# A change to a kernel

A Trainium2 kernel in raw Bass. Each change is traced through the code before it is run; then its result is given, and at the end why.

## The inputs

From the reference program:

~~~python
kernel_name = 'mk_adj_preln_d4_adj_r2_82f669'
~~~

The reference program's inputs, by name, type and shape:

~~~text
x: float32 [8, 1024, 128]
adj: int32 [8, 1024, 1024]
L0_gnn_W: float32 [256, 128]
L0_gnn_b: float32 [128]
L1_gnn_W: float32 [128, 128]
L1_gnn_a: float32 [256, 1]
L2_gnn_W: float32 [128, 128]
L2_gnn_b: float32 [128]
L2_gnn_a: float32 [4, 64]
L3_gnn_W: float32 [128, 128]
L3_gnn_a: float32 [256, 1]
~~~

## The kernel

This version passes the check below. Parts that the changes do not touch are left out, as marked.

~~~python
from contextlib import ExitStack
import concourse.bass as bass
from concourse import mybir
P = 128
F32 = mybir.dt.float32
BF16 = mybir.dt.bfloat16
I32 = mybir.dt.int32
U32 = mybir.dt.uint32
ALU = mybir.AluOpType
ACT = mybir.ActivationFunctionType
AX = mybir.AxisListType
S = 25
EPS = 1e-5
SLOPE = 0.2
RSQRT_SEED = 0x5F3759DF
STEEP = 2.0 ** 100
class Chain:
    def __init__(self, eng, sem):
        self.eng, self.sem, self.n = eng, sem, 0
    def __call__(self, ins):
        self.n += 1
        return ins.then_inc(self.sem, 1)
    def settle(self, n=None):
        self.eng.wait_ge(self.sem, self.n if n is None else n)
    def restart(self):
        self.settle()
        self.eng.sem_clear(self.sem)
        self.n = 0
def graph_layers(nc, x, adj, w0, b0, w1, a1, w2, b2, a2, w3, a3, out):
    B, N, C = x.shape
    T = N // P
    HEADS = [0, 1, a2.shape[0], 1]
    HM = max(HEADS)
    G0 = [0, 0, 1, 1 + HM]
    NG = sum(HEADS)
    GROUPS = [0, 1, 2, 1]
    A0 = [0, 0, T, 3 * T]
    NA = 4 * T
    QUAD = 4
    Q = N // QUAD
    KV = 8 * ((S + 7) // 8)
    SLOTS = 3
    ROWS = N + 1
    CH = 2
    TC = T // CH
    assert C == P and N % P == 0 and T == 8 and HM == 4 and B % 2 == 0
    H0_TURNS = (3, 4, 5)
    H0_PRODUCTS = 6
    def width(layer):
        return C // HEADS[layer] + 1
    def second_group(layer, i):
        if layer != 2 or not -1 <= i < T - 1:
            return []
        return [(HM // 2 + q // T, q % T) for q in range(2 * i + 3 if i >= 0 else 0, min(2 * i + 5, 2 * T))]
    ALONE = T // 2
    def shared(k, t):
        return k != G0[2] or t < ALONE
    def rough_count(k, t):
        return k * T - (k > G0[2]) * (T - ALONE) + t + 1
    NR = rough_count(NG - 1, T - 1)
    LISTS = {
        (1, -1): (3, 2), (1, 2): (4, 3), (1, 6): (5, 4), (2, 3): (6, 5), (2, 10): (7, 6), (3, -2): (None, 7),
        (3, 2): (8, None), (3, 4): (9, 8), (3, 6): (10, 9),
    }
    MAXIMA = {(1, 4): 0, (2, -3): 1, (2, -2): 2, (2, 9): 3, (3, -3): 4, (3, 1): 5, (3, 5): 6}
    TURNS = {(1, 0): 4, (1, 2): 5, (1, 5): 6, (1, 7): 7, (3, 1): 8, (3, 3): 9, (3, 5): 10, (3, 7): 11}
    CODES = {(1, -1): 3, (1, 2): 4, (1, 6): 5, (2, 3): 6, (2, 10): 7, (3, 2): 8, (3, 4): 9, (3, 6): 10}
    HALF_NORMS = ((1, 6), (2, 12))
    EARLY = 3
    def ahead(b, t, more2):
        return [(b + 1 + t // T, t % T)] if t < T or more2 else []
    table = nc.dram_tensor("h0_table", (B * ROWS, C), F32).ap()
    table_v = table.rearrange("(b r) c -> b r c", r=ROWS)
    x_v = x.rearrange("b (t p) c -> b p t c", p=P)
    out_v = out.rearrange("b (t p) c -> b p t c", p=P)
    adj_v = adj.rearrange("b (t p) n -> b t p n", p=P)
    with ExitStack() as ctx:
        def sb(name, shape, dt=F32):
            return ctx.enter_context(nc.sbuf_tensor(name, shape, dt))
        def ps(name, shape, dt=F32):
            return ctx.enter_context(nc.psum_tensor(name, shape, dt))
        def sem(name):
            return ctx.enter_context(nc.semaphore(name))
        ident = sb("ident", [P, P])
        ident_bf = sb("ident_bf", [P, P], BF16)
        ones = sb("ones", [P, P])
        quad_bits = sb("quad_bits", [P, P // QUAD], BF16)
        code_base = sb("code_base", [P, Q])
        bit_of = sb("bit_of", [P, QUAD], I32)
        place = sb("place", [P, QUAD])
        first_row = sb("first_row", [P, 1])
        w0_sb = sb("w0_sb", [P, 2, C])
        b0_row = sb("b0_row", [1, C])
        wr = [None] + [sb(f"wr{l}", [P, C + 3 * HEADS[l]]) for l in (1, 2, 3)]
        wa1 = [None] + [sb(f"wa1_{l}", [P, HEADS[l], P]) for l in (1, 2, 3)]
        b2_all = sb("b2_all", [P, C + 3 * HM])
        b2_col = sb("b2_col", [P, 1])
        adj_in = sb("adj_in", [P, N], I32)
        adj_bf = sb("adj_bf", [P, N], BF16)
        mask_next = sb("mask_next", [P, T, N], BF16)
        mask = sb("mask", [P, T, N], BF16)
        edges = sb("edges", [P, HM, T, N], BF16)
        codes = sb("codes", [P, Q])
        top = sb("top", [P, KV])
        top_near = sb("top_near", [P, KV])
        top_int = sb("top_int", [P, KV], I32)
        quad_up = sb("quad_up", [P, KV], I32)
        bits = sb("bits", [P, KV, QUAD], I32)
        near = sb("near", [P, KV * QUAD])
        index = sb("index", [P, T, KV], U32)
        idle = sb("idle", [1, 2])
        gathered = sb("gathered", [P, SLOTS, S * C])
        agg = sb("agg", [P, T, C])
        x_next = sb("x_next", [P, T, C])
        xc = sb("xc", [P, T, C])
        h = sb("h", [P, T, C])
        hT = sb("hT", [P, N])
        stats = sb("stats", [P, T, 6])
        meanvar_one = sb("meanvar_one", [P, T, 2])
        meanvar = sb("meanvar", [P, B, T, 2])
        var = sb("var", [P, B, T])
        root = sb("root", [P, B, T])
        rstd = sb("rstd", [P, B, T])
        shift = sb("shift", [P, B, T])
        wh = sb("wh", [P, T, C + 3 * HM])
        top_s2 = sb("top_s2", [P, HM])
        top_row = sb("top_row", [HM, 1])
        top_diag = sb("top_diag", [HM, HM])
        top_all = sb("top_all", [P, HM])
        s2_rel = sb("s2_rel", [P, T * HM])
        t_all = sb("t_all", [P, T * HM])
        t_neg = sb("t_neg", [P, T * HM])
        t_pos = sb("t_pos", [P, T * HM])
        s2_steep = sb("s2_steep", [P, T * HM])
        f1 = sb("f1", [P, T * HM])
        f2 = sb("f2", [P, T * HM])
        f2n = sb("f2n", [P, T * HM])
        e1 = sb("e1", [P, T * HM])
        e2 = sb("e2", [P, T * HM])
        cols = sb("cols", [P, T * 2 * (C + HM)])
        part = sb("part", [P, 3, T * 2 * (C + HM)], BF16)
        npart = sb("npart", [P, 3, T * (C + HM)], BF16)
        second = sb("second", [P, 2, C + 1])
        rden = sb("rden", [P, 2, HM // 2])
        aggT = cols[:, N:2 * N]
        numer = cols[:, 0:2 * (C + 1)].rearrange("p (k c) -> p k c", k=2)
        y = cols[:, 4 * C:6 * C].rearrange("p (k c) -> p k c", k=2)
        y_neg = cols[:, 6 * C:8 * C].rearrange("p (k c) -> p k c", k=2)
        room = edges[:, :, :, :].bitcast(F32).rearrange("p h t n -> p (h t n)")
        x_all = room[:, 0:B * T * C].rearrange("p (b t c) -> p b t c", b=B, t=T)
        h_all = room[:, B * T * C:2 * B * T * C].rearrange("p (b t c) -> p b t c", b=B, t=T)
        b2_row = aggT[0:1, 2 * P:2 * P + C + 3 * HM]
        w_turned = (hT[:, C:2 * C], hT[:, 2 * C:3 * C])
        ps_mask = ps("ps_mask", [P, T, P], BF16)
        ps_x = ps("ps_x", [P, 2, 512])
        ps_s = ps("ps_s", [P, 2, 512])
        ps_acc = ps("ps_acc", [P, 2, 512])
        ps_small = ps("ps_small", [P, 512])
        ps_code = ps_small[:, 512 - Q:512]
        ps_w = [ps_acc[:, 0, :], ps_acc[:, 1, :]]
        ps_wa = [ps_s[:, 0, :], ps_acc[:, 0, :], ps_acc[:, 1, :]]
        def s1_row(g):
            return (ps_s, ps_x)[g % 2][:, :, :]
        weights_in = sem("weights_in")
        consts_ready = sem("consts_ready")
        diag_ready = sem("diag_ready")
        wprep_ps = sem("wprep_ps")
        wprep_sb = sem("wprep_sb")
        weights_ready = sem("weights_ready")
        all_loaded = [sem("all_loaded0"), sem("all_loaded1")]
        x_loaded = sem("x_loaded")
        h0_loaded = sem("h0_loaded")
        table_stored = sem("table_stored")
        rows_stored = sem("rows_stored")
        adj_loaded = sem("adj_loaded")
        gather_done = [sem(f"gather_done{k}") for k in range(SLOTS)]
        chain_done = sem("chain_done")
        adj_cast = sem("adj_cast")
        mask_ps = sem("mask_ps")
        mask_next_ready = sem("mask_next_ready")
        mask_ready = sem("mask_ready")
        codes_ps = sem("codes_ps")
        codes_used = sem("codes_used")
        index_ready = sem("index_ready")
        idle_done = sem("idle_done")
        gather_free = sem("gather_free")
        norm_ready = sem("norm_ready")
        h_ready = sem("h_ready")
        turned_ps = sem("turned_ps")
        turned_sb = sem("turned_sb")
        sage_ps = sem("sage_ps")
        sage_used = sem("sage_used")
        wh_ps = sem("wh_ps")
        wh_sb = sem("wh_sb")
        s1_ps = sem("s1_ps")
        top_ready = sem("top_ready")
        top_turned = sem("top_turned")
        top_diag_ready = sem("top_diag_ready")
        top_spread = sem("top_spread")
        exp_in_ready = sem("exp_in_ready")
        exp_ready = sem("exp_ready")
        steep_ready = sem("steep_ready")
        cols_ready = sem("cols_ready")
        hi_ready = sem("hi_ready")
        rest_ready = sem("rest_ready")
        mid_ready = sem("mid_ready")
        lo_ready = sem("lo_ready")
        nparts_ready = sem("nparts_ready")
        rough_ready = sem("rough_ready")
        edges_ready = sem("edges_ready")
        acc_ready = sem("acc_ready")
        second_ready = sem("second_ready")
        acc_used = sem("acc_used")
        y_neg_ready = sem("y_neg_ready")
        elu_ready = sem("elu_ready")
        x_done = sem("x_done")
        block = ctx.enter_context(nc.Block())
        @block.sync
        def _(sp):
            def load(dst, src):
                sp.dma_start(dst, src, allow_slow_non_contiguous=True).then_inc(weights_in, 16)
            def load_adj(b, t):
                if not (isinstance(b, int) and b * T + t == 0):
                    sp.wait_ge(adj_cast, b * T + t)
                sp.dma_start(adj_in[:, :], adj_v[b, t]).then_inc(adj_loaded, 16)
            def table_rows(b):
                return table_v[b, 0:N, :].rearrange("(t p) c -> p t c", p=P)
            def turn(b, more, more2):
                if more:
                    for t in range(EARLY + 3, T + EARLY + 3):
                        if t == T + EARLY - 1:
                            sp.wait_ge(turned_ps, 10 * (b + 1))
                            sp.dma_start(h[:, :, :], table_rows(b + 1)).then_inc(h0_loaded, 16)
                        for at in ahead(b, t, more2):
                            load_adj(*at)
                        if t == EARLY + 3:
                            sp.wait_ge(sage_used, 2 * b + 2)
                            sp.dma_start(x_next[:, :, :], x_v[b + 1]).then_inc(x_loaded, 16)
                for half in range(2):
                    ts = slice(half * T // 2, (half + 1) * T // 2)
                    sp.wait_ge(x_done, 2 * b + half + 1)
                    sp.dma_start(out_v[b][:, ts, :], xc[:, ts, :]).then_inc(rows_stored, 16)
# ... lines 243 to 264 left out
            D = C // HM
# ... lines 266 to 282 left out
        def _(pool):
# ... lines 284 to 299 left out
            with pool.Fori(0, B) as b:
                for t in range(T):
# ... lines 302 to 307 left out
                    for k in range(S):
                        nc.gpsimd.indirect_dma_start(
                            out=gathered[:, t % SLOTS, k * C:(k + 1) * C], out_offset=None, in_=table,
                            in_offset=bass.IndirectOffsetOnAxis(ap=index[:, t, k:k + 1], axis=0),
                        ).then_inc(gather_done[t % SLOTS], 16)
        @block.vector
        def _(dve):
            step = Chain(dve, chain_done)
            def row_stats(src, t):
                step(nc.vector.bn_stats(out=stats[:, t, :], in_=src[:, t, :]))
            def invert(bs, ts=slice(0, T)):
                v, r, q = var[:, bs, ts], rstd[:, bs, ts], root[:, bs, ts]
                step(nc.vector.tensor_scalar(v, meanvar[:, bs, ts, 1], EPS, None, ALU.add))
                step.settle()
                step(nc.vector.tensor_scalar(q.bitcast(I32), v.bitcast(I32), 1, None, ALU.logical_shift_right))
                step.settle()
                step(nc.vector.tensor_scalar(r.bitcast(I32), q.bitcast(I32), -1.0, float(RSQRT_SEED),
# ... lines 325 to 337 left out
            def norm(tiles):
                step.settle()
                for t in tiles:
                    step(nc.vector.bn_aggr(out=meanvar[:, 0, t, :], in_=stats[:, t, :]))
                step.settle()
                invert(slice(0, 1), slice(tiles[0], tiles[-1] + 1))
# ... lines 344 to 357 left out
            def list_parts(quads_of, neighbours_of):
                pairs = []
                step.settle()
                if neighbours_of:
                    b, t = neighbours_of
                    dve.wait_ge(codes_used, b * T + t + 1)
                    step(nc.vector.tensor_scalar(quad_up[:, :], top_int[:, :], 4, None, ALU.logical_shift_right))
                    up_done = step.n
                    step(nc.vector.tensor_tensor(
# ... lines 367 to 395 left out
            def next_rows():
                step.settle()
                step(nc.vector.tensor_scalar(first_row[:, :], first_row[:, :], float(ROWS), None, ALU.add))
                step.settle()
            def take_maximum(b, t):
                of_slot = len(range(t % SLOTS, T, SLOTS))
                dve.wait_ge(gather_done[t % SLOTS], b * (16 * S * of_slot) + 16 * S * (t // SLOTS + 1))
                nc.vector.tensor_reduce(agg[:, t, :], gathered[:, t % SLOTS, :].rearrange("p (k c) -> p c k", k=S),
                                        AX.X, ALU.max).then_inc(gather_free, 1)
            def beside(b, layer, i, more2):
                if (layer, i) in MAXIMA:
                    take_maximum(b + 1, MAXIMA[layer, i])
                if (layer, i) in LISTS:
                    quads_of, neighbours_of = ([] if t is None else ahead(b, t, more2) for t in LISTS[layer, i])
                    if LISTS[layer, i][1] == T and neighbours_of:
                        next_rows()
                    if quads_of or neighbours_of:
                        list_parts(*(at[0] if at else None for at in (quads_of, neighbours_of)))
            def attention(b, layer, more, more2):
                H, D1 = HEADS[layer], width(layer)
                D = D1 - 1
                HT = T * H
# ... lines 418 to 421 left out
                def small(tile):
                    return tile[:, 0:HT].rearrange("p (t h) -> p t h", h=H)
                def mark_edges(g, tiles):
                    k = G0[layer] + g
                    for t in tiles:
                        dve.wait_ge(rough_ready, b * NR + rough_count(k, t if shared(k, t) else ALONE - 1))
                        if shared(k, t):
                            ins = nc.vector.tensor_tensor(edges[:, g, t, :], edges[:, g, t, :], mask[:, t, :], ALU.min)
                        else:
                            ins = nc.vector.scalar_tensor_tensor(
                                out=edges[:, g, t, :], in0=s1_row(k).rearrange("p a n -> p (a n)"),
                                scalar=minus_s2[:, t, g:g + 1], in1=mask[:, t, :],
                                op0=ALU.is_gt, op1=ALU.mult)
                        ins.then_inc(edges_ready, 1)
# ... lines 436 to 446 left out
                nc.vector.tensor_reduce(top_s2[:, 0:H], s2.rearrange("p t h -> p h t"), AX.X, ALU.max)\
                  .then_inc(top_ready, 1)
                nc.vector.tensor_scalar(small(s2_steep), minus_s2, -STEEP, None, ALU.mult).then_inc(steep_ready, 1)
                dve.wait_ge(top_turned, m + 1)
                step(nc.vector.tensor_reduce(top_row[0:H, :], ps_small[0:H, 0:P], AX.X, ALU.max))
                step.settle()
                nc.vector.tensor_scalar(top_diag[0:H, 0:H], ident[0:H, 0:H], top_row[0:H, 0:1], None, ALU.mult)\
                  .then_inc(top_diag_ready, 1)
                dve.wait_ge(top_spread, m + 1)
# ... lines 456 to 460 left out
                step.settle()
                nc.vector.tensor_scalar(t_neg[:, 0:HT], t_all[:, 0:HT], 0.0, None, ALU.min).then_inc(exp_in_ready, 1)
                nc.vector.tensor_scalar(t_pos[:, 0:HT], t_all[:, 0:HT], 0.0, None, ALU.max).then_inc(exp_in_ready, 1)
                dve.wait_ge(exp_ready, 2 * m + 1)
                step(nc.vector.tensor_scalar(f2n[:, 0:HT], f2[:, 0:HT], -1.0, None, ALU.mult))
                step.settle()
                cv = cols[:, 0:HT * 2 * D1].rearrange("p (t h s d) -> p t h s d", h=H, s=2, d=D1)
                whv = wh[:, :, 0:C].rearrange("p t (h d) -> p t h d", d=D)
                W = TC * H * 2 * D1
# ... lines 470 to 489 left out
                for c in range(CH):
# ... lines 491 to 495 left out
                    nc.vector.tensor_scalar(
                        npart[:, :, c * W // 2:(c + 1) * W // 2].rearrange("p k (q d) -> p k q d", d=D1),
                        part[:, :, c * W:(c + 1) * W].rearrange("p k (q s d) -> p k q s d", s=2, d=D1)[:, :, :, 1, :],
                        -1.0, None, ALU.mult).then_inc(nparts_ready, 1)
                mark_edges(0, range(int(layer == 2), T))
                HG = H // GROUPS[layer]
                for g in range(1, HG):
                    mark_edges(g, range(T))
                for i in range(GROUPS[layer] * T):
                    t, g0 = i % T, i // T * HG
                    if (layer, i) in HALF_NORMS:
# ... lines 507 to 533 left out
                    if layer == 1:
# ... lines 535 to 538 left out
                        step.settle()
                        nc.vector.tensor_scalar(y_neg[:, :, :], y[:, :, :], 0.0, None, ALU.min)\
                          .then_inc(y_neg_ready, 1)
                        xs = xc[:, t - 1:t + 1, :]
# ... lines 543 to 561 left out
            def add_elu(b, pair):
                dve.wait_ge(elu_ready, b * (T // 2) + pair + 1)
                step.settle()
                xs = xc[:, 2 * pair:2 * pair + 2, :]
                step(nc.vector.scalar_tensor_tensor(out=xs, in0=y_neg[:, :, :], scalar=-1.0, in1=xs,
                                                    op0=ALU.add, op1=ALU.add))
                step.settle()
                for k in range(2):
                    row_stats(xc, 2 * pair + k)
            def turn(b, more, more2):
                take_maximum(b, T - 1)
                dve.wait_ge(x_loaded, b * 16 + 16)
                dve.wait_ge(rows_stored, b * 32 + 16)
                for half in range(2):
                    ts = slice(half * 4, half * 4 + 4)
                    dve.wait_ge(sage_ps, 2 * b + half + 1)
                    nc.vector.scalar_tensor_tensor(
                        out=xc[:, ts, :], in0=ps_s[:, half, :].rearrange("p (t c) -> p t c", c=C), scalar=0.0,
                        in1=x_next[:, ts, :], op0=ALU.max, op1=ALU.add).then_inc(sage_used, 1)
                    dve.wait_ge(sage_used, 2 * b + half + 1)
                    for t in range(half * 4, half * 4 + 4):
                        row_stats(xc, t)
                for layer in (1, 2, 3):
                    norm(range(T) if layer == 1 else range(T // 2, T))
                    if more:
                        beside(b, layer, -1, more2)
                    attention(b, layer, more, more2)
            nc.vector.memset(ident[:, :], 0.0).then_inc(consts_ready, 1)
            nc.vector.memset(ident_bf[:, :], 0.0).then_inc(consts_ready, 1)
            nc.vector.memset(aggT[:, 16:N], 0.0).then_inc(consts_ready, 1)
            nc.vector.memset(first_row[:, :], float(N)).then_inc(gather_free, 2)
            step(nc.vector.memset(ones[:, :], 1.0))
            for k in range(QUAD):
                step(nc.vector.memset(bit_of[:, k:k + 1], 8 >> k))
                step(nc.vector.memset(place[:, k:k + 1], float(k)))
            step.restart()
            for g in range(2):
                dve.wait_ge(all_loaded[g], 16 * (B // 2))
                with dve.Fori(g * B // 2, (g + 1) * B // 2) as b:
                    for t in range(T):
                        step(nc.vector.bn_stats(out=stats[:, t, :], in_=x_all[:, b, t, :]))
                    step.settle()
                    for t in range(T):
                        step(nc.vector.bn_aggr(out=meanvar_one[:, t, :], in_=stats[:, t, :]))
                    step.settle()
                    step(nc.vector.tensor_copy(meanvar[:, b, :, :], meanvar_one[:, :, :]))
                    step.restart()
                invert(slice(g * B // 2, (g + 1) * B // 2))
                step.restart()
            dve.wait_ge(diag_ready, 1)
            dve.wait_ge(gather_free, 2)
            list_parts((0, 0), None)
            list_parts((0, 1), (0, 0))
            for n, l in enumerate((1, 3, 2)):
                H = HEADS[l]
                if l == 2:
                    dve.wait_ge(wprep_ps, 5)
                    step(nc.vector.tensor_copy(wr[2][:, 0:C], ps_x[:, 0, 0:C]))
                    step(nc.vector.tensor_copy(b2_row[:, C:C + 2 * H], ps_wa[2][0:1, 64:64 + 2 * H]))
                    step.settle()
                    nc.vector.scalar_tensor_tensor(
                        out=b2_row[:, C + 2 * H:C + 3 * H], in0=b2_row[:, C:C + H], scalar=-1.0,
                        in1=b2_row[:, C + H:C + 2 * H], op0=ALU.mult, op1=ALU.subtract).then_inc(wprep_sb, 1)
                    dve.wait_ge(wprep_ps, 6)
                    step(nc.vector.tensor_copy(b2_all[:, :], ps_x[:, 1, 0:C + 3 * H]))
                else:
                    dve.wait_ge(wprep_ps, 2 * n + 1)
                    nc.vector.tensor_copy(w_turned[n], ps_x[:, n, 0:C]).then_inc(wprep_sb, 1)
                    dve.wait_ge(wprep_ps, 2 * n + 2)
                step(nc.vector.tensor_copy(wr[l][:, C:C + 2 * H], ps_wa[n][:, 0:2 * H]))
                step(nc.vector.tensor_scalar(wr[l][:, C + 2 * H:C + 3 * H], ps_wa[n][:, H:2 * H],
                                             -1.0, None, ALU.mult))
                step.settle()
                for g in range(H):
                    nc.vector.tensor_scalar(wa1[l][:, g, :], ones[:, :], wr[l][:, C + g:C + g + 1], None,
                                            ALU.mult).then_inc(weights_ready, 1)
            for t in range(2, 4):
                list_parts((0, t), (0, t - 1))
            for t in range(4, T):
                list_parts((0, t), (0, t - 1))
                take_maximum(0, t - 4)
            list_parts((1, 0), (0, T - 1))
            take_maximum(0, T - 4)
            next_rows()
            for t in range(1, EARLY):
                list_parts((1, t), (1, t - 1))
                take_maximum(0, T - 4 + t)
            step.restart()
            with dve.Fori(0, B - 2) as b:
                turn(b, True, True)
                step.restart()
            turn(B - 2, True, False)
            turn(B - 1, False, False)
        @block.scalar
        def _(act):
            def norm(src, dst, k, tiles):
                for t in tiles:
                    nc.scalar.activation(dst[:, t, :], src[:, t, :], ACT.Relu, bias=shift[:, k, t:t + 1],
                                         scale=rstd[:, k, t:t + 1]).then_inc(h_ready, 1)
            def cast_mask(b, t):
                n = b * T + t
                act.wait_ge(adj_loaded, b * (16 * T) + 16 * (t + 1))
                if not (isinstance(b, int) and n == 0):
                    act.wait_ge(mask_ps, n)
                nc.scalar.activation(adj_bf[:, :], adj_in[:, :], ACT.Copy).then_inc(adj_cast, 1)
            def keep_mask(b, t):
                act.wait_ge(mask_ps, b * T + t + 1)
                if not (isinstance(b, int) and b == 0):
                    act.wait_ge(mask_ready, (b - 1) * T + t + 1)
                nc.scalar.activation(mask_next[:, :, t * P:(t + 1) * P], ps_mask[:, :, :], ACT.Copy)\
                  .then_inc(mask_next_ready, 1)
            def keep_and_cast(b, t, more2):
                for at in ahead(b, t, more2):
                    keep_mask(*at)
                for at in ahead(b, t + 1, more2):
                    cast_mask(*at)
            def bring_forward(b, t):
                nc.scalar.activation(mask[:, :, t * P:(t + 1) * P], mask_next[:, :, t * P:(t + 1) * P], ACT.Copy)\
                  .then_inc(mask_ready, 1)
            def keep_turned(b, s, half, dst):
                act.wait_ge(turned_ps, b * 10 + 2 * s + half + 1)
                nc.scalar.activation(dst[:, half * 512:(half + 1) * 512], ps_x[:, half, :], ACT.Copy)\
                  .then_inc(turned_sb, 1)
            def rough_edges(b, k, tiles):
                layer = max(l for l in (1, 2, 3) if k >= G0[l])
                g = k - G0[layer]
                act.wait_ge(s1_ps, b * NG + k + 1)
                for t in tiles:
                    at = t * HEADS[layer] + g
                    nc.scalar.activation(edges[:, g, t, :], s1_row(k).rearrange("p a n -> p (a n)"), ACT.Relu,
                                         bias=s2_steep[:, at:at + 1], scale=STEEP).then_inc(rough_ready, 1)
            def attention(b, layer):
                H, D1 = HEADS[layer], width(layer)
                HT = T * H
                W = TC * H * 2 * D1
                if layer == 1:
                    act.wait_ge(norm_ready, b * 5 + 3)
                    norm(xc, h, 0, range(0, 6))
                    keep_turned(b, layer + 1, 0, hT)
                    norm(xc, h, 0, range(6, T))
                else:
                    keep_turned(b, layer + 1, 0, hT)
                    act.wait_ge(norm_ready, b * 5 + 2 * layer + 1)
                    norm(xc, h, 0, range(T // 2, T))
                keep_turned(b, layer + 1, 1, hT)
                act.wait_ge(steep_ready, b * 3 + layer)
                act.wait_ge(exp_in_ready, b * 6 + 2 * layer)
                nc.scalar.activation(f1[:, 0:HT], s2_rel[:, 0:HT], ACT.Exp)
                nc.scalar.activation(f2[:, 0:HT], s2_rel[:, 0:HT], ACT.Exp, scale=SLOPE)\
                  .then_inc(exp_ready, 1)
                for c in range(CH):
                    act.wait_ge(cols_ready, b * (3 * CH) + CH * (layer - 1) + c + 1)
                    nc.scalar.activation(part[:, 0, c * W:(c + 1) * W], cols[:, c * W:(c + 1) * W], ACT.Copy)\
                      .then_inc(hi_ready, 1)
                nc.scalar.activation(e1[:, 0:HT], t_neg[:, 0:HT], ACT.Exp, scale=1.0 - SLOPE)
                nc.scalar.activation(e2[:, 0:HT], t_pos[:, 0:HT], ACT.Exp, scale=SLOPE - 1.0)\
                  .then_inc(exp_ready, 1)
                rough_edges(b, G0[layer], [0])
                for c in range(CH):
                    act.wait_ge(rest_ready, b * (3 * CH) + CH * (layer - 1) + c + 1)
                    nc.scalar.activation(part[:, 1, c * W:(c + 1) * W], cols[:, c * W:(c + 1) * W], ACT.Copy)\
                      .then_inc(mid_ready, 1)
                rough_edges(b, G0[layer], range(1, T if layer != 2 else ALONE))
                if layer == 2:
                    rough_edges(b, G0[2] + 1, range(T))
                for g, j in second_group(layer, -1):
                    rough_edges(b, G0[2] + g, [j])
            def second_half(b, layer, i):
                H, D1 = HEADS[layer], width(layer)
                HG = H // GROUPS[layer]
                t, g0 = i % T, i // T * HG
                n = b * NA + A0[layer] + i
                act.wait_ge(acc_ready, n + 1)
                if i >= 2:
                    act.wait_ge(acc_used, n - 1)
                acc = ps_acc[:, i % 2, 0:2 * HG * D1].rearrange("p (h s d) -> p h s d", h=HG, s=2)
                for g in range(HG):
                    at = t * H + g0 + g
                    ins = nc.scalar.activation(second[:, i % 2, g * D1:(g + 1) * D1], acc[:, g, 1, :],
                                               ACT.Copy, scale=e2[:, at:at + 1])
                ins.then_inc(second_ready, 1)
            def elu_exp(b, pair):
                act.wait_ge(y_neg_ready, b * (T // 2) + pair + 1)
                nc.scalar.activation(y_neg[:, :, :], y_neg[:, :, :], ACT.Exp).then_inc(elu_ready, 1)
            def turn(b, more, more2):
                keep_turned(b, 1, 1, aggT)
                for layer in (1, 2, 3):
                    attention(b, layer)
                    for i in range(GROUPS[layer] * T):
                        if more and (layer, i) in TURNS:
                            keep_and_cast(b, TURNS[layer, i], more2)
                        for g, j in second_group(layer, i):
                            rough_edges(b, G0[2] + g, [j])
                        second_half(b, layer, i)
                        if layer == 1 and i and i % 2 == 0:
                            elu_exp(b, i // 2 - 1)
                        if (layer, i) in HALF_NORMS:
                            act.wait_ge(norm_ready, b * 5 + 2 * layer + 2)
                            norm(xc, h, 0, range(T // 2))
                        if more and layer == 3:
                            if i == 0:
                                act.wait_ge(mask_next_ready, b * T + 2 * T)
                            bring_forward(b + 1, i)
                            if i in H0_TURNS:
                                keep_turned(b + 1, *divmod(H0_TURNS.index(i), 2), (hT, hT, aggT)[H0_TURNS.index(i)])
                    if layer == 1:
                        elu_exp(b, T // 2 - 1)
            cast_mask(0, 0)
            for t in range(2):
                keep_mask(0, t)
                cast_mask(0, t + 1)
            for g in range(2):
                act.wait_ge(norm_ready, g + 1)
                with act.Fori(g * B // 2, (g + 1) * B // 2) as b:
                    norm(x_all[:, b], h_all[:, b], b, range(T))
            for t in range(2, T):
                keep_mask(0, t)
                cast_mask((t + 1) // T, (t + 1) % T)
            act.wait_ge(mask_next_ready, T)
            for t in range(T):
                bring_forward(0, t)
            for half in range(2):
                keep_turned(0, 0, half, hT)
            keep_mask(1, 0)
            cast_mask(1, 1)
            keep_turned(0, 1, 0, aggT)
            for t in range(1, EARLY + 1):
                keep_mask(1, t)
                cast_mask(1, t + 1)
            with act.Fori(0, B - 2) as b:
                turn(b, True, True)
            turn(B - 2, True, False)
            turn(B - 1, False, False)
        @block.tensor
        def _(pe):
            def turn_mask(b, t):
                n = b * T + t
                pe.wait_ge(adj_cast, n + 1)
                if not (isinstance(b, int) and n == 0):
                    pe.wait_ge(mask_next_ready, n)
                for j in range(T):
                    ins = nc.tensor.transpose(ps_mask[:, j, :], adj_bf[:, j * P:(j + 1) * P], ident_bf[:, :])
                ins.then_inc(mask_ps, 1)
            def make_codes(b, t):
                n = b * T + t
                pe.wait_ge(mask_next_ready, n + 1)
                if not (isinstance(b, int) and n == 0):
                    pe.wait_ge(codes_used, n)
                for j in range(T):
                    ins = nc.tensor.matmul(ps_code[:, j * (P // QUAD):(j + 1) * (P // QUAD)],
                                           mask_next[:, j, t * P:(t + 1) * P], quad_bits[:, :],
                                           start=True, stop=True)
                ins.then_inc(codes_ps, 1)
            def turn_features(b, s, half, src, norms=None):
                if s:
                    pe.wait_ge(turned_sb, b * 10 + 2 * s + half - 1)
                for t in range(4 * half, 4 * half + 4):
                    if norms is not None:
                        pe.wait_ge(h_ready, norms + t + 1)
                    ins = nc.tensor.transpose(ps_x[:, half, t % 4 * P:(t % 4 + 1) * P], src[:, t, :], ident[:, :])
                ins.then_inc(turned_ps, 1)
            def turn_early(b, k):
                if k == 0:
                    pe.wait_ge(h0_loaded, b * 16 + 16)
                if k == 2:
                    pe.wait_ge(gather_free, b * T + T // 2 + 2)
                turn_features(b, k // 2, k % 2, (h, h, agg)[k])
            def sage_part(s, t, src, start, stop):
                o = ps_s[:, t // 4, t % 4 * P:(t % 4 + 1) * P]
                return nc.tensor.matmul(o, src[:, t * P:(t + 1) * P], w0_sb[:, s, :], start=start, stop=stop,
                                        skip_group_check=True)
            def sage_h(b):
                pe.wait_ge(turned_sb, b * 10 + 2)
                for t in range(T):
                    sage_part(0, t, hT, start=(t % 4 == 0), stop=False)
                    nc.tensor.matmul(ps_s[:, t // 4, t % 4 * P:(t % 4 + 1) * P], ones[0:1, :], b0_row[:, :],
                                     start=False, stop=False, skip_group_check=True)
            def sage(b):
                pe.wait_ge(gather_free, b * T + T + 2)
                turn_features(b, 1, 1, agg)
                for half in range(2):
                    pe.wait_ge(turned_sb, b * 10 + 3 + half)
                    for t in range(4 * half, 4 * half + 4):
                        ins = sage_part(1, t, aggT, start=False, stop=(t % 4 == 3))
                    ins.then_inc(sage_ps, 1)
            def beside(b, layer, i, more2):
                if (layer, i) in CODES:
                    for at in ahead(b, CODES[layer, i], more2):
                        make_codes(*at)
                if (layer, i) in TURNS:
                    for at in ahead(b, TURNS[layer, i], more2):
                        turn_mask(*at)
            def attention(b, layer, more, more2):
                H, D1 = HEADS[layer], width(layer)
                m = b * 3 + (layer - 1)
                WW = C + 3 * H
                def spread_s1(g):
                    k = G0[layer] + g
                    for half in range(2):
                        ins = nc.tensor.matmul(s1_row(k)[:, half, :], wa1[layer][:, g, :],
                                               hT[:, half * 512:(half + 1) * 512], start=True, stop=True)
                    ins.then_inc(s1_ps, 1)
                for half in range(2):
                    turn_features(b, layer + 1, half, h, b * (3 * T) + (B + layer - 1) * T)
                for t in range(T):
                    n = b * 24 + 8 * (layer - 1) + t
                    if t % 4 == 0:
                        pe.wait_ge(turned_sb, b * 10 + 2 * layer + 3 + t // 4)
                    if t >= 2:
                        pe.wait_ge(wh_sb, n - 1)
                    o = ps_w[t % 2][:, 0:WW]
                    if layer > 1 and t < 2:
                        pe.wait_ge(acc_used, b * NA + A0[layer] + t - 1)
                    nc.tensor.matmul(o, hT[:, t * P:(t + 1) * P], wr[layer][:, :], start=True, stop=True)\
                      .then_inc(wh_ps, 1)
                pe.wait_ge(top_ready, m + 1)
                nc.tensor.transpose(ps_small[0:H, 0:P], top_s2[:, 0:H], ident[:, :]).then_inc(top_turned, 1)
                pe.wait_ge(top_diag_ready, m + 1)
                nc.tensor.matmul(ps_small[:, 0:H], ones[0:H, :], top_diag[0:H, 0:H], start=True, stop=True)\
                  .then_inc(top_spread, 1)
                for g in range(min(H, 2)):
                    spread_s1(g)
                if layer == 2:
                    pe.wait_ge(edges_ready, b * (NG * T) + (G0[layer] + 1) * T)
                    spread_s1(2)
                    pe.wait_ge(rough_ready, b * NR + rough_count(G0[2] + 1, T - 1))
                    spread_s1(3)
                WJ = 2 * H * D1
                HG = H // GROUPS[layer]
                for i in range(GROUPS[layer] * T):
                    if more:
                        beside(b, layer, i, more2)
                    if more and layer == 3 and i in H0_TURNS:
                        turn_early(b + 1, H0_TURNS.index(i))
                    if more and layer == 3 and i == H0_PRODUCTS:
                        sage_h(b + 1)
                    t, g0 = i % T, i // T * HG
                    n = b * NA + A0[layer] + i
                    if i >= 2:
                        pe.wait_ge(acc_used, n - 1)
                    acc = ps_acc[:, i % 2, 0:2 * HG * D1]
                    acc_v = acc.rearrange("p (h s d) -> p h s d", h=HG, s=2)
                    for j in range(T):
                        if i == 0 and j % TC == 0:
                            pe.wait_ge(nparts_ready, b * (3 * CH) + CH * (layer - 1) + j // TC + 1)
                        if t == 0:
                            pe.wait_ge(edges_ready, b * (NG * T) + (G0[layer] + g0 + HG - 1) * T + j + 1)
                        for g in range(HG):
                            for k in range(3):
                                at = j * WJ + (g0 + g) * 2 * D1
                                nc.tensor.matmul(acc[:, g * 2 * D1:(g + 1) * 2 * D1],
                                                 edges[:, g0 + g, j, t * P:(t + 1) * P], part[:, k, at:at + 2 * D1],
                                                 start=(j == g == k == 0), stop=False, skip_group_check=True)
                        for k in range(3):
                            at = j * (WJ // 2) + g0 * D1
                            ins = nc.tensor.matmul(acc_v[:, :, 1, :], mask[:, j, t * P:(t + 1) * P],
                                                   npart[:, k, at:at + HG * D1].rearrange("p (h d) -> p h d", h=HG),
                                                   start=False, stop=(j == T - 1 and k == 2), skip_group_check=True)
                    ins.then_inc(acc_ready, 1)
            def turn(b, more, more2):
                sage(b)
                for layer in (1, 2, 3):
                    if more:
                        beside(b, layer, -1, more2)
                    attention(b, layer, more, more2)
            pe.wait_ge(diag_ready, 9)
            for t in range(2):
                turn_mask(0, t)
                make_codes(0, t)
            pe.wait_ge(weights_in, 16 * (11 + 2 * HM))
            for n, l in enumerate((1, 3)):
                nc.tensor.transpose(ps_x[:, n, 0:C], wr[l][:, 0:C], ident[:, :]).then_inc(wprep_ps, 1)
                pe.wait_ge(wprep_sb, n + 1)
                nc.tensor.matmul(ps_wa[n][:, 0:2], w_turned[n], aggT[:, 2 * l:2 * l + 2],
                                 start=True, stop=True).then_inc(wprep_ps, 1)
            block_diag = aggT[:, 16:16 + 2 * HM]
            nc.tensor.matmul(ps_wa[2][:, 0:2 * HM], hT[:, 0:C], block_diag, start=True, stop=True)
            nc.tensor.matmul(ps_wa[2][0:1, 64:64 + 2 * HM], b2_col[:, 0:1], block_diag, start=True, stop=True)
            pe.wait_ge(wprep_sb, 1)
            nc.tensor.transpose(ps_x[:, 0, 0:C], hT[:, 0:C], ident[:, :]).then_inc(wprep_ps, 1)
            pe.wait_ge(wprep_sb, 3)
            nc.tensor.matmul(ps_x[:, 1, 0:C + 3 * HM], ones[0:1, :], b2_row[:, :], start=True, stop=True)\
              .then_inc(wprep_ps, 1)
            for t in range(2, T):
                turn_mask(0, t)
                make_codes(0, t)
            pe.wait_ge(weights_ready, NG)
            turn_early(0, 0)
            turn_early(0, 1)
            turn_mask(1, 0)
            make_codes(1, 0)
            turn_early(0, 2)
            sage_h(0)
            for t in range(1, EARLY):
                turn_mask(1, t)
                make_codes(1, t)
            turn_mask(1, EARLY)
            with pe.Fori(0, B - 2) as b:
                turn(b, True, True)
            turn(B - 2, True, False)
            turn(B - 1, False, False)
_INS = ['x', 'adj', 'L0_gnn_W', 'L0_gnn_b', 'L1_gnn_W', 'L1_gnn_a', 'L2_gnn_W', 'L2_gnn_b', 'L2_gnn_a', 'L3_gnn_W',
        'L3_gnn_a']
_OUTS = [((8, 1024, 128), 'float32')]
def kernel(**inputs):
    import numpy as _np
    import concourse.bacc as _bacc
    from concourse import mybir as _mybir
    from concourse.bass_utils import run_bass_kernel_spmd as _run
    nc = _bacc.Bacc("TRN2", target_bir_lowering=False, num_devices=1)
    arrays, args = {}, []
    for name in _INS:
        a = _np.ascontiguousarray(inputs[name])
        arrays[f"in_{name}_dram"] = a
        args.append(nc.dram_tensor(f"in_{name}_dram", a.shape, _mybir.dt.from_np(a.dtype), kind="ExternalInput").ap())
    for i, (shape, dtype) in enumerate(_OUTS):
        dt = _mybir.dt.from_np(_np.dtype(dtype))
        args.append(nc.dram_tensor(f"out_{i}_dram", shape, dt, kind="ExternalOutput").ap())
    graph_layers(nc, *args)
    r = _run(nc, [arrays], core_ids=[0])
    got = tuple(r.results[0][f"out_{i}_dram"] for i in range(len(_OUTS)))
    return got[0]
~~~

## The check

Each version is built for the chip and then run in the instruction-level simulator with its race detector on. The run must end, and the outputs must be finite and agree with the reference within bounds. A version can fail by a data race, a semaphore race, a deadlock, NaN or inf, wrong values, a read of memory that it has not written, or a refusal by the build. The simulator fills memory that was never written with NaN and refuses most reads of bytes that still belong to an earlier tile. The race detector takes semaphore waits and drains, with what follows from them, as order. Queue order serves between TensorE's matmuls and transposes, except in the row-tile case below; on another engine it does not order a compute instruction's write after an earlier compute instruction's read, whatever the distance. It also counts as data races, when nothing orders them, two engines on one PSUM bank and 32-partition quadrant, reads included; two matmuls from different row tiles of one tiling mode into one bank and quadrant; and two Pool instructions in which different Q7 cores both read or both write the same 16 partitions, the cores being counted from each operand's start partition. A wait on an engine's compute instruction covers its earlier compute instructions. Most reads of SBUF or PSUM bytes last written under another tensor's name are refused, padding included.

## Change 1, to the kernel above

~~~diff
--- before.py
+++ after.py
@@ -59,12 +59,12 @@
         return k * T - (k > G0[2]) * (T - ALONE) + t + 1
     NR = rough_count(NG - 1, T - 1)
     LISTS = {
-        (1, -1): (3, 2), (1, 2): (4, 3), (1, 6): (5, 4), (2, 3): (6, 5), (2, 10): (7, 6), (3, -2): (None, 7),
+        (1, -1): (3, 2), (1, 0): (4, 3), (1, 4): (5, 4), (2, -1): (6, 5), (2, 10): (7, 6), (3, -2): (None, 7),
         (3, 2): (8, None), (3, 4): (9, 8), (3, 6): (10, 9),
     }
-    MAXIMA = {(1, 4): 0, (2, -3): 1, (2, -2): 2, (2, 9): 3, (3, -3): 4, (3, 1): 5, (3, 5): 6}
-    TURNS = {(1, 0): 4, (1, 2): 5, (1, 5): 6, (1, 7): 7, (3, 1): 8, (3, 3): 9, (3, 5): 10, (3, 7): 11}
-    CODES = {(1, -1): 3, (1, 2): 4, (1, 6): 5, (2, 3): 6, (2, 10): 7, (3, 2): 8, (3, 4): 9, (3, 6): 10}
+    MAXIMA = {(1, 2): 0, (2, -3): 1, (2, 2): 2, (2, 12): 3, (3, -3): 4, (3, 0): 5, (3, 5): 6}
+    TURNS = {(1, -1): 4, (1, 1): 5, (1, 5): 6, (1, 7): 7, (3, 1): 8, (3, 3): 9, (3, 5): 10, (3, 7): 11}
+    CODES = {(1, -1): 3, (1, 0): 4, (1, 4): 5, (2, -1): 6, (2, 10): 7, (3, 2): 8, (3, 4): 9, (3, 6): 10}
     HALF_NORMS = ((1, 6), (2, 12))
     EARLY = 3
     def ahead(b, t, more2):
@@ -746,10 +746,12 @@
             def turn(b, more, more2):
                 keep_turned(b, 1, 1, aggT)
                 for layer in (1, 2, 3):
-                    attention(b, layer)
-                    for i in range(GROUPS[layer] * T):
+                    for i in range(-1, GROUPS[layer] * T):
                         if more and (layer, i) in TURNS:
                             keep_and_cast(b, TURNS[layer, i], more2)
+                        if i < 0:
+                            attention(b, layer)
+                            continue
                         for g, j in second_group(layer, i):
                             rough_edges(b, G0[2] + g, [j])
                         second_half(b, layer, i)
~~~

### Trace

1. The diff, hunk by hunk.
 - LISTS: DVE list work 4/3 moves from (1,2) to (1,0), 5/4 from (1,6) to (1,4), 6/5 from (2,3) to (2,-1). Touches `codes`, `top*`, `index`, reads of `ps_code`, `codes_used`, `index_ready`.
 - MAXIMA: 0 to (1,2), 2 to (2,2), 3 to (2,12), 5 to (3,0). Touches `gathered`, `agg`, `gather_free`.
 - TURNS: 4 to (1,-1), 5 to (1,1). Touches `ps_mask`, `adj_bf`, `mask_next`, `adj_cast`, `mask_ps`, `mask_next_ready`.
 - CODES: 4 to (1,0), 5 to (1,4), 6 to (2,-1). PE writes `ps_code`, a part of `ps_small`.
 - ACT `turn`: the loop starts at -1; `keep_and_cast` for (1,-1) runs before `attention(b, layer)`.

2. ACT hunk. At i = -1 only (1,-1) is in TURNS, so ACT does `keep_mask(b+1,4)`, `cast_mask(b+1,5)`, then `attention(b,1)` and `continue`. For layers 2 and 3, i = -1 gives attention only. The remaining body is not run at -1, so `bring_forward` and `second_half` keep their counts.

3. Do the mask handshakes close at b = 0? `turn_mask(1,4)` on PE waits `adj_cast` >= 13 and `mask_next_ready` >= 12; the ACT prologue reaches `keep_mask(1,3)` and `cast_mask(1,4)`, giving exactly 12 and 13. ACT then waits `mask_ps` >= 13 (PE after `sage(0)`) and `mask_ready` >= 5, which the prologue's `bring_forward` met. `sage` needs `turned_sb` from `keep_turned(b,1,1,aggT)`, still ahead of the new call. `cast_mask(1,5)` waits `adj_loaded` for tile 13. The SP loads of a turn run t = 6 to 13, and t = 13 is `(b+2, 5)`, so a later turn finds it issued before the turn's stores. The prologue's loads are left out; by the same pattern they end with (1,5). No cycle here.

4. The following mask steps: PE (1,1) turns tile 5, needing cast 5 and keep 4, both from ACT (1,-1). ACT (1,1) keeps 5 and casts 6, whose load waits `adj_cast` through 5. PE (1,5) turns 6, (1,7) turns 7 with cast 7 from ACT (1,5). Closed.

5. Code handshakes. `make_codes(b+1,t)` waits keep t and `codes_used` >= n.
 - t = 3 at (1,-1): n = 11 at b = 0, and tiles through (1,2) were listed in the prologue.
 - t = 4 at (1,0): keep 4 from ACT (1,-1), `codes_used` >= 12 from DVE (1,-1).
 - t = 5 at (1,4): keep 5 from ACT (1,1), `codes_used` >= 13 from DVE (1,0).
 - t = 6 at (2,-1): keep 6 from ACT (1,5), `codes_used` >= 14 from DVE (1,4).
 - t = 7 at (2,10): keep 7 from ACT (1,7), list 6 from DVE (2,-1).
 All producers come earlier, so no deadlock. The exact increment in `list_parts` is left out; its printed wait `codes_used, b * T + t + 1` for the neighbours fits one per quad pass.

6. Maxima. Tile 0's index comes from the turn before. Tile 2 at (2,2) needs neighbours 2 from (1,-1). Tile 3 at (2,12) needs neighbours 3 from (1,0) and slot 0 freed by maximum 0 at (1,2). Tile 4 at (3,-3) needs neighbours 4 from (1,4) and slot 1 freed at (2,-3). Tile 5 at (3,0) needs neighbours 5 from (2,-1) and slot 2 freed at (2,2). Tile 6 at (3,5) needs neighbours 6 from (2,10) and slot 0 freed at (2,12). PE's `turn_early` k = 2 at (3,5) waits `gather_free` for maxima 0 to 3, all earlier. The order stays 0 to 7. `agg[:, 0, :]` is overwritten at (1,2), after DVE waited `sage_ps`, which follows PE's transposes of `agg`. Closed.

7. PSUM banks of the moved codes. `ps_small = ps("ps_small", [P, 512])` is 2 KiB per partition, one bank. `ps_code = ps_small[:, 512 - Q:512]` takes columns 256 to 511. Columns 0 to 127 serve the transposed maxima, and columns 0 to H-1 the spread: `nc.tensor.matmul(ps_small[:, 0:H], ...).then_inc(top_spread, 1)`. The Trainium skill's PSUM page says a different address in the same bank and quadrant still collides. So does every write of `ps_code` stand ordered with DVE's reads of the spread values?

8. (2,-1), tile 6. PE's `codes_used` wait covers the list 5 reads at DVE (1,4), which lie after layer 1's spread read. DVE reads tile 6's codes before layer 2's `top_ready` increment, on which PE's layer 2 transpose waits. This placement closes.

9. (1,4), tile 5. PE has passed i = 0, with `pe.wait_ge(nparts_ready, ...)` and `edges_ready`, both DVE increments after the spread read. Closed.

10. (1,0), tile 4. The PE stream in layer 1 is: transpose of `top_s2`; wait `top_diag_ready`; spread matmul; `spread_s1(0)` (H = 1, no wait, and the layer 2 waits do not apply); then the i loop. Its first act at i = 0 is `beside(b, layer, i, more2)`, ahead of the `nparts_ready` and `edges_ready` waits in the j loop and of `acc_used` (only i >= 2). Thus `make_codes(b+1,4)` has only two waits:
 - `mask_next_ready` >= 13 at b = 0: from ACT's `keep_mask(1,4)`, now before ACT's attention;
 - `codes_used` >= 12: from DVE's beside (1,-1), before DVE's attention.
 Neither follows DVE's `dve.wait_ge(top_spread, m + 1)`.

11. What does DVE do after that wait? The lines directly after it are partly left out. Yet the spread result exists only in `ps_small[:, 0:H]`, the wait is DVE's, and `top_all` and the printed `t_all` work depend on it, so the read of that bank by DVE follows the wait. It spans all 128 partitions, as does the `ps_code` write: all four quadrants shared.

12. Is there an indirect order? The last DVE fact PE holds is `top_diag_ready`, incremented before the spread read. `wh_sb` is earlier still. The matmuls of `spread_s1` delay PE in time but are not an order against DVE. Before the change, tile 4's codes stood at (1,2), behind the i = 0 waits on `nparts_ready`; that protection is gone. The access pair is PE write of `ps_small[:, 256:512]` against DVE read of `ps_small[:, 0:1]`, already at b = 0.

13. Weighing: semaphore counts, slots and mask handshakes close, with no hang. The unordered pair in step 12 exists in every turn with `more`, and the race detector counts different engines on one bank and quadrant. Values would probably be right since columns are disjoint, so the forecast is a PSUM bank race between PE's early `make_codes` and DVE's read of the spread maximum.

Verdict before the run: it fails with a data race (chance of passing: 6 in 100).

### Result

The version failed with a data race.

~~~text
PsumBankConflict: PSUM bank conflict (core 0): DVE READ(ps_small) and the earlier PE WRITE(ps_small) both use PSUM bank 7, partitions 0-31, and nothing orders them: the earlier instruction is PE instruction #276 and engine DVE is only synchronized with PE instructions through #266.
Prior Instruction I-6720 :  PE Matmult out=[dt.float32@ps_small_set+480:[[512, 128], [1, 32]]] in=[dt.bfloat16@quad_bits_set:[[32, 128], [1, 32]], dt.bfloat16@mask_next_set+7680:[[8192, 128], [1, 128]]] start_tensor_calc=True stop_tensor_calc=True tile_size=(128, 128) tile_position=(0, 0)  update:S[codes_ps]++1
Current Instruction I-1861 : DVE TensorCopy wait:S[top_spread]>=R[DVE_tmp_1854] out=[dt.float32@top_all_set:[[4, 128], [1, 1]]] in=[dt.float32@ps_small_set:[[512, 128], [1, 1]]]  update:S[chain_done]++1
~~~

## Trying a fix

Steps 10 to 12 found this fault. `ps_small` offset 480 is `j = 7`, and `mask_next` offset 7680 is tile 4. DVE's `top_spread` copy knows PE through #266, not #276. PE must wait for DVE work after that read: `exp_in_ready` supplies it and keeps (1,0).

~~~diff
--- before.py
+++ after.py
@@ -889,4 +889,5 @@
                     pe.wait_ge(rough_ready, b * NR + rough_count(G0[2] + 1, T - 1))
                     spread_s1(3)
+                pe.wait_ge(exp_in_ready, 2 * m + 2)
                 WJ = 2 * H * D1
                 HG = H // GROUPS[layer]
~~~

Both `exp_in_ready` increments of a layer follow DVE's spread read, so the wait orders tile 4's codes after it. The count is `b * 6 + 2 * layer`, as on ACT, and the next layer's increments come after this layer's products. DVE needs only PE's spread, already issued, so no cycle appears. The remaining risk is a second fault among the moved lists and maxima whose lines are partly left out; the trace found their handshakes closed. Chance of passing: 88 in 100.

The patched version passed the check.

The run confirms that waiting for `exp_in_ready` closes the reported pair with the moved tables kept, and it shows no second fault; the patched version was not run on a chip. The patch cures the fault. It gives up the overlap of tile 4's codes with DVE's work up to `t_pos`. In layers 2 and 3 the wait guards no codes at i = 0. Moving tile 4's codes and list to (1, 1) is another, untried place.

## Why change 1 failed

The deciding rule is in the message and in the Trainium skill's PSUM page: two engines on one bank and quadrant collide, reads included, even at disjoint columns. A chip that overlaps them raises `PSUM_COLLISION` and may return wrong maxima. No run on a chip is shown, so whether the two accesses overlap there is not known. Before the change, tile 4's codes stood at (1, 2), behind the `nparts_ready` and `edges_ready` waits of i = 0.

The trace in hindsight. Step 10 decided it, with step 12 ruling out an indirect order. Step 13 gave a wrong reason when it held that values would probably be right because the columns are disjoint: on a chip a colliding read mostly returns wrong data, at disjoint columns too.

Step 11 inferred DVE's read from left-out lines; the message confirms it as a TensorCopy into `top_all`. Step 5 assumed one `codes_used` increment per quad pass, also left out. The patched version, which keeps the moved tables and ACT order, is consistent with that count and supports the no-deadlock findings of steps 3 to 6 in the simulator.

To carry over. When an engine's access to a shared PSUM bank and quadrant moves, list which waits no longer stand between it and the other engines' accesses there. Check that waits still order each such pair, one way or the other, reads included and even where the columns are disjoint.
